# A change to a kernel

A Trainium2 kernel in Tile. Each change is traced through the code before it is run; then its result is given, and at the end why.

## The inputs

From the reference program:

~~~python
kernel_name = 'mk_xattn_seq_d1_seqx_r2_4a6faf'
~~~

The reference program's inputs, by name, type and shape:

~~~text
x: float32 [2, 2048, 512]
ctx_1024: float32 [2, 77, 512]
L0_xattn_enc_in_w: float32 [1536, 512]
L0_xattn_enc_in_b: float32 [1536]
L0_xattn_enc_out_w: float32 [512, 512]
L0_xattn_enc_out_b: float32 [512]
L0_xattn_enc_ff1_w: float32 [2048, 512]
L0_xattn_enc_ff1_b: float32 [2048]
L0_xattn_enc_ff2_w: float32 [512, 2048]
L0_xattn_enc_ff2_b: float32 [512]
L0_xattn_enc_n1_s: float32 [512]
L0_xattn_enc_n1_b: float32 [512]
L0_xattn_enc_n2_s: float32 [512]
L0_xattn_enc_n2_b: float32 [512]
L0_xattn_enc_rel: float32 [256, 16]
L0_xattn_dec_sa_in_w: float32 [1536, 512]
L0_xattn_dec_sa_in_b: float32 [1536]
L0_xattn_dec_sa_out_w: float32 [512, 512]
L0_xattn_dec_sa_out_b: float32 [512]
L0_xattn_dec_ca_in_w: float32 [1536, 512]
L0_xattn_dec_ca_in_b: float32 [1536]
L0_xattn_dec_ca_out_w: float32 [512, 512]
L0_xattn_dec_ca_out_b: float32 [512]
L0_xattn_dec_ff1_w: float32 [2048, 512]
L0_xattn_dec_ff1_b: float32 [2048]
L0_xattn_dec_ff2_w: float32 [512, 2048]
L0_xattn_dec_ff2_b: float32 [512]
L0_xattn_dec_n1_s: float32 [512]
L0_xattn_dec_n1_b: float32 [512]
L0_xattn_dec_n2_s: float32 [512]
L0_xattn_dec_n2_b: float32 [512]
L0_xattn_dec_n3_s: float32 [512]
L0_xattn_dec_n3_b: float32 [512]
L0_xattn_dec_rel_self: float32 [256, 16]
L0_xattn_dec_rel_cross: float32 [256, 16]
~~~

## The kernel

This version passes the check below. Parts that the changes do not touch are left out, as marked.

~~~python
import math
from contextlib import ExitStack
import concourse.bass as bass
import concourse.tile as tile
from concourse import mybir
from concourse.bass import ts
from concourse.masks import make_identity
from concourse._compat import with_exitstack
F32 = mybir.dt.float32
AF = mybir.ActivationFunctionType
ALU = mybir.AluOpType
AX = mybir.AxisListType
PSUM = bass.MemoryType.PSUM
DRAM = bass.MemoryType.DRAM
P = 128
B, T, S, D = 2, 2048, 77, 512
H, HD, DFF = 16, 32, 2048
NC = D // P
NF = DFF // P
HC = P // HD
MB = 512
NMB = T // MB
TB = MB // P
EPS = 1e-6
# ... lines 25 to 31 stand in the diff
    ("dec_n3_s", D), ("dec_n3_b", D),
    ("enc_in_b", 3 * D), ("dec_sa_in_b", 3 * D), ("dec_ca_in_b", 3 * D),
    ("enc_ff1_b", DFF), ("dec_ff1_b", DFF),
]
_COL, NVEC = {}, 0
for _n, _w in _VECS:
    _COL[_n] = NVEC
    NVEC += _w // P
_ROWS = ["enc_bv", "enc_out_b", "enc_ff2_b", "sa_bv", "dec_sa_out_b", "ca_bv", "dec_ca_out_b", "dec_ff2_b"]
LT = 384
RB = 32
NREL = 2 * P - 1
@with_exitstack
def tile_encoder_decoder(ctx: ExitStack, tc: tile.TileContext, ins, out):
    nc = tc.nc
    x, src = ins["x"], ins["ctx_1024"]
    out_rows = out.rearrange("b (m t p) d -> b m p t d", p=P, t=TB)
    x_rows = x.rearrange("b (m t p) d -> b m p t d", p=P, t=TB)
    def wchunk(name, c0, n=D):
        return ins[name][:, c0 : c0 + n].rearrange("(c p) o -> p c o", p=P)
    const = ctx.enter_context(tc.tile_pool(name="const", bufs=1))
    dram = ctx.enter_context(tc.tile_pool(name="dram", bufs=1, space=DRAM))
    ident = const.tile([P, P], F32, name="ident")
    make_identity(nc, ident)
    mhalf = const.tile([P, TB], F32, name="mhalf")
# ... lines 57 to 64 stand in the diff
    def bcast_row(pool, name):
        t = pool.tile([P, D], F32, name=f"row_{name}", tag=f"row_{name}")
        i = _ROWS.index(name)
        nc.sync.dma_start(t, ins["rows"][i : i + 1, :].to_broadcast([P, D]))
        return t
    tz = []
    with tc.tile_pool(name="rel", bufs=1) as rp:
        rel = rp.tile([H, 3, NREL], F32, name="rel")
        nc.sync.dma_start(rel, ins["rel"].rearrange("m h u -> h m u"))
        v = rp.tile([H, 3, LT], F32, name="v")
        nc.vector.memset(v, 0.0)
        for m in range(3):
            nc.vector.tensor_scalar(
                v[:, m, P : P + NREL], rel[:, m, :], rel[:, m, 0:1], None, ALU.subtract
            )
        nc.vector.memset(v[:, 1, 2 * P : LT], NEG)
        for m in range(3):
            z = dram.tile([H, RB + 1, LT], F32, name=f"tz{m}", tag=f"tz{m}")
            nc.sync.dma_start(z[:, :RB, :], v[:, m : m + 1, :].to_broadcast([H, RB, LT]))
            tz.append(z)
    def bias_tile(dst, m, nq, nk, off):
        flat = tz[m].rearrange("h b t -> h (b t)")
        for r0 in range(0, nq, RB):
            n = min(RB, nq - r0)
            o = off - r0
            skew = flat[:, o : o + RB * (LT - 1)].rearrange("h (b u) -> b h u", u=LT - 1)
            nc.sync.dma_start(dst[r0 : r0 + n], skew[:n, :, :nk])
    def layernorm(sb, sm, xs, npart):
        n = len(xs)
        st = sm.tile([P, TB, 6], F32, name="bnst", tag="bnst")
        mv = sm.tile([P, TB, 2], F32, name="bnmv", tag="bnmv")
        for i, xi in enumerate(xs):
            nc.vector.bn_stats(st[:npart, i, :], xi)
            nc.vector.bn_aggr(mv[:npart, i, :], st[:npart, i, :])
        ve = sm.tile([P, TB], F32, name="ve", tag="ve")
        nc.vector.tensor_scalar_add(ve[:npart, :n], mv[:npart, :n, 1], EPS)
        rs = sm.tile([P, TB], F32, name="rstd", tag="rstd")
        nc.gpsimd.tensor_tensor(rs[:npart, :n], ve[:npart, :n], mhalf[:npart, :n], ALU.pow)
        for i, xi in enumerate(xs):
            xn = sb.tile([P, D], F32, name="xn", tag="xn", bufs=2)[:npart]
            nc.vector.tensor_scalar(
                xn, xi, mv[:npart, i, 0:1], rs[:npart, i : i + 1], ALU.subtract, ALU.mult
            )
            yield i, xn
    def transposed(ps, tag, xn, npart, dst, scale=None, bias=None):
        pt = ps.tile([P, NC, P], F32, name="pt_" + tag, tag=tag)
        for c in range(NC):
            nc.tensor.transpose(pt[:, c, :npart], xn[:, ts(c, P)], ident[:npart, :npart])
        if scale is None:
            nc.vector.tensor_copy(dst, pt[:, :, :npart])
            return
        for c in range(NC):
            if c % 2:
                nc.scalar.activation(
                    dst[:, c, :], pt[:, c, :npart], AF.Identity, bias=vec(bias, c), scale=vec(scale, c)
                )
            else:
                nc.vector.tensor_scalar(
                    dst[:, c, :], pt[:, c, :npart], vec(scale, c), vec(bias, c), ALU.mult, ALU.add
                )
    def project(ps, tag, w, xT, n, done, nout=NC):
        for o in range(nout):
            mm = ps.tile([P, MB], F32, name="pr_" + tag, tag=tag)
            for c in range(NC):
                nc.tensor.matmul(
                    mm[:, :n], w[:, c, ts(o, P)], xT[:, c, :n], start=(c == 0), stop=(c == NC - 1)
                )
            done(o, mm[:, :n])
    def rows_of(ps, tag, xT, w, nrow, nch=NC):
        mm = ps.tile([P, D], F32, name="ro_" + tag, tag=tag)
        for c in range(nch):
            nc.tensor.matmul(mm[:nrow, :], xT[:, c, :], w[:, c, :], start=(c == 0), stop=(c == nch - 1))
        return mm[:nrow, :]
    def q_done(dst, name):
        def done(o, mm):
            nc.vector.tensor_scalar(dst[:, o, : mm.shape[1]], mm, vec(name, o), SCALE, ALU.add, ALU.mult)
        return done
    def k_done(dst, name):
        def done(o, mm):
            nc.scalar.activation(dst[:, o, : mm.shape[1]], mm, AF.Identity, bias=vec(name, NC + o))
        return done
    def relu_done(dst, name):
        def done(o, mm, f0=0):
            f = f0 + o
            d = dst[:, f, : mm.shape[1]]
            if f % 2:
                nc.scalar.activation(d, mm, AF.Relu, bias=vec(name, f))
            else:
                nc.vector.tensor_scalar(d, mm, vec(name, f), 0.0, ALU.add, ALU.max)
        return done
    def short_attention(sb, sm, ps, qT, kT, v, nq, bias, dst):
        sc = ps.tile([P, HC, 512], F32, name="sc", tag="sc", bufs=1)
        for g in range(NC):
            for r in range(HC):
                rows = slice(r * HD, (r + 1) * HD)
                nc.tensor.matmul(
                    sc[:nq, r, ts(g, S)], qT[rows, g, :], kT[rows, g, :], start=True, stop=True
                )
        s4 = sc[:nq, :, : NC * S].rearrange("p r (g k) -> p r g k", k=S)
        pr = sb.tile([P, HC, NC, S], F32, name="pr", tag="pr", bufs=2)
        prq = pr[:nq]
        if bias is not None:
            nc.vector.tensor_tensor(prq, s4, bias.rearrange("p (g r) k -> p r g k", r=HC), ALU.add)
            s4 = prq
        mx = sm.tile([P, HC, NC], F32, name="mx4", tag="mx4")
        nc.vector.tensor_reduce(mx[:nq], s4, AX.X, ALU.max)
        wide = [nq, HC, NC, S]
        nc.vector.tensor_tensor(prq, s4, mx[:nq, :, :, None].to_broadcast(wide), ALU.subtract)
        nc.scalar.activation(prq, prq, AF.Exp)
        su = sm.tile([P, HC, NC], F32, name="su4", tag="su4")
        nc.vector.tensor_reduce(su[:nq], prq, AX.X, ALU.add)
        ri = sm.tile([P, HC, NC], F32, name="ri4", tag="ri4")
        nc.vector.reciprocal(ri[:nq], su[:nq])
        nc.gpsimd.tensor_tensor(prq, prq, ri[:nq, :, :, None].to_broadcast(wide), ALU.mult)
        ot = ps.tile([P, NC, P], F32, name="ot", tag="ot", bufs=1)
        for g in range(NC):
            pt = ps.tile([S, HC, P], F32, name="pt", tag="pt", bufs=1)
            for r in range(HC):
                nc.tensor.transpose(pt[:, r, :nq], pr[:nq, r, g, :], ident[:nq, :nq])
            pts = sb.tile([S, HC, P], F32, name="pts", tag="pts", bufs=3)
            if g % 2:
                nc.vector.tensor_copy(pts[:, :, :nq], pt[:, :, :nq])
            else:
                nc.scalar.copy(pts[:, :, :nq], pt[:, :, :nq])
            for r in range(HC):
                h = g * HC + r
                nc.tensor.matmul(
                    ot[r * HD : (r + 1) * HD, g, :nq], v[:, ts(h, HD)], pts[:, r, :nq],
# ... lines 193 to 428 stand in the diff
        tc.tile_pool(name="bsm", bufs=3) as sm,
        tc.tile_pool(name="bps", bufs=2, space=PSUM) as ps,
        tc.manual_schedule(),
    ):
        w_q = bw.tile([P, NC, D], F32, name="w_q")
# ... lines 434 to 439 stand in the diff
            for t, y in enumerate(ys):
                nc.sync.dma_start(y, y1[b][m][:, t, :])
            return ys
        def norm_steps(ys, n, row, tag, nT):
            st = sm.tile([P, TB, 6], F32, name="bnst", tag="bnst")
            mv = sm.tile([P, TB, 2], F32, name="bnmv", tag="bnmv")
            ve = sm.tile([P, TB], F32, name="ve", tag="ve")
            rs = sm.tile([P, TB], F32, name="rstd", tag="rstd")
            for t, y in enumerate(ys):
                nc.vector.bn_stats(st[:, t, :], y)
                nc.vector.bn_aggr(mv[:, t, :], st[:, t, :])
                if t % 2:
                    yield
            nc.vector.tensor_scalar_add(ve, mv[:, :, 1], EPS)
            nc.gpsimd.tensor_tensor(rs, ve, mhalf, ALU.pow)
            yield
            for t, y in enumerate(ys):
                xn = sb.tile([P, D], F32, name="xn", tag="xn", bufs=2)
                nc.vector.tensor_scalar(xn, y, mv[:, t, 0:1], rs[:, t : t + 1], ALU.subtract, ALU.mult)
                nc.gpsimd.tensor_tensor(y, y, row, ALU.add)
                yield
                pt = ps.tile([P, NC, P], F32, name="pt_n", tag=tag)
                for c in range(NC):
                    nc.tensor.transpose(pt[:, c, :], xn[:, ts(c, P)], ident)
                yield
                for c in range(NC):
                    d = nT[:, c, ts(t, P)]
                    sc, bi = vec(f"dec_{n}_s", c), vec(f"dec_{n}_b", c)
                    if c % 2:
                        nc.scalar.activation(d, pt[:, c, :], AF.Identity, bias=bi, scale=sc)
                    else:
                        nc.vector.tensor_scalar(d, pt[:, c, :], sc, bi, ALU.mult, ALU.add)
        def attend_steps(b, i, q, y):
            kT, v = ckT[:, :, ts(b, S)], cv[:, b, :]
            pr = sb.tile([P, HC, NC, S], F32, name="pr", tag="pr", bufs=2)
            mx = sm.tile([P, HC, NC], F32, name="mx4", tag="mx4")
            su = sm.tile([P, HC, NC], F32, name="su4", tag="su4")
            ri = sm.tile([P, HC, NC], F32, name="ri4", tag="ri4")
            for r0 in range(0, HC, 2):
                rr = slice(r0, r0 + 2)
                sc = ps.tile([P, 2, 512], F32, name="sc", tag="sc", bufs=1)
# ... lines 481 to 505 left out
            ot = ps.tile([P, NC, P], F32, name="ot", tag="ot", bufs=1)
# ... lines 507 to 514 left out
                pt = ps.tile([S, HC, P], F32, name="pt", tag="pt", bufs=1)
# ... lines 516 to 520 left out
                pts = sb.tile([S, HC, P], F32, name="pts", tag="pts", bufs=3)
# ... lines 522 to 529 left out
            oT = sb.tile([P, NC, P], F32, name="oT", tag="oT", bufs=2)
# ... lines 531 to 535 left out
        def cross_steps(b, m, ys, nT3):
            nT = sb.tile([P, NC, MB], F32, name="nT", tag="nT", bufs=1)
            yield from norm_steps(ys, "n2", bo, "cm", nT)
            qT = sb.tile([P, NC, MB], F32, name="qT", tag="qT")
            for o in range(NC):
# ... lines 541 to 544 left out
                q_done(qT, "dec_ca_in_b")(o, mm)
            going = []
            todo = [
                attend_steps(b, m * TB + t, qT[:, :, ts(t, P)], ys[t]) for t in range(TB)
            ]
            tick = 0
            while todo or going:
                if todo and tick % 8 == 0:
                    going.append(todo.pop(0))
                going = [g for g in going if next(g, going) is not going]
                tick += 1
                yield
            yield from norm_steps(ys, "n3", b2, "cm", nT3)
        def forward_groups(b, m, ys, nT):
            hT = sb.tile([P, NF, MB], F32, name="hT", tag="hT")
            done = relu_done(hT, "dec_ff1_b")
            for f in range(NF):
                mm = ps.tile([P, MB], F32, name="ff1", tag="mm")
                for c in range(NC):
                    nc.tensor.matmul(mm, w_1[:, c, ts(f, P)], nT[:, c, :], start=(c == 0), stop=(c == NC - 1))
                done(f, mm)
                yield
            for t in range(TB):
                mm = ps.tile([P, D], F32, name="ff2", tag="mm")
                for f in range(NF):
                    nc.tensor.matmul(mm, hT[:, f, ts(t, P)], w_2[:, f, :], start=(f == 0), stop=(f == NF - 1))
                    if f % NC == NC - 1 and f < NF - 1:
                        yield
                nc.vector.tensor_tensor(ys[t], mm, ys[t], ALU.add)
                nc.sync.dma_start(out_rows[b, m, :, t, :], ys[t])
                yield
# ... lines 576 to 581 stand in the diff
            bias_tile(cb[i], 2, P, S, 255 - P * i)
        nc.sync.dma_start(w_o, wchunk("dec_ca_out_wT", 0))
        nc.sync.dma_start(w_1, wchunk("dec_ff1_wT", 0, DFF))
        nc.sync.dma_start(w_2, ins["dec_ff2_wT"].rearrange("(c p) o -> p c o", p=P))
        CROSS, GROUPS = 72, NF + TB * NC
        def new_nT3():
            return sb.tile([P, NC, MB], F32, name="nT3", tag="nT3", bufs=2)
        nT3 = new_nT3()
        for _ in cross_steps(*steps[0], ys, nT3):
            pass
        for n, (b, m) in enumerate(steps):
            cur, nT = ys, nT3
            side = iter(())
            if n + 1 < len(steps):
                ys, nT3 = new_y(*steps[n + 1]), new_nT3()
                side = cross_steps(*steps[n + 1], ys, nT3)
            taken = 0
            for k, _ in enumerate(forward_groups(b, m, cur, nT)):
                while taken < (k + 1) * CROSS // GROUPS:
                    next(side, None)
                    taken += 1
            for _ in side:
                pass
def _laid_out(inputs):
    import numpy as np
    g = {k.removeprefix("L0_xattn_"): np.asarray(v) for k, v in inputs.items()}
    arrays = {"x": g["x"], "ctx_1024": g["ctx_1024"]}
    for n in ("enc_in_w", "enc_out_w", "enc_ff1_w", "enc_ff2_w", "dec_sa_in_w", "dec_sa_out_w",
              "dec_ca_in_w", "dec_ca_out_w", "dec_ff1_w", "dec_ff2_w"):
        arrays[n + "T"] = g[n].T
    arrays["vecs"] = np.concatenate([g[n].reshape(-1, P).T for n, _ in _VECS], axis=1)
    values = {"enc_bv": g["enc_in_b"][2 * D :], "sa_bv": g["dec_sa_in_b"][2 * D :], "ca_bv": g["dec_ca_in_b"][2 * D :]}
# ... lines 614 to 618 left out
def kernel(**inputs):
# ... lines 620 to 622 left out
    arrays, ins = {}, {}
    for name, a in _laid_out(inputs).items():
        arrays[f"in_{name}_dram"] = a
        ins[name] = nc.dram_tensor(
            f"in_{name}_dram", a.shape, mybir.dt.from_np(a.dtype), kind="ExternalInput"
        ).ap()
# ... lines 629 to 633 left out
~~~

## The check

Each version is built for the chip and then run in the instruction-level simulator with its race detector on. The run must end, and the outputs must be finite and agree with the reference within bounds. A version can fail by a data race, a semaphore race, a deadlock, NaN or inf, wrong values, a read of memory that it has not written, or a refusal by the build. The simulator fills memory that was never written with NaN and refuses most reads of bytes that still belong to an earlier tile. Tile gives a tile its slot at its first write; tiles of one tag take their slots in the order in which the code first writes them, while other ready work may be reordered; a deadlock over slots is found when the kernel is built.

## Change 1, to the kernel above

~~~diff
--- before.py
+++ after.py
@@ -25,7 +25,6 @@
 SCALE = 1.0 / math.sqrt(HD)
 NEG = -1e30
 LOWEST = -3.0e38
-GH = 2
 _VECS = [
     ("enc_n1_s", D), ("enc_n1_b", D), ("enc_n2_s", D), ("enc_n2_b", D),
     ("dec_n1_s", D), ("dec_n1_b", D), ("dec_n2_s", D), ("dec_n2_b", D),
@@ -57,8 +56,8 @@
     nc.gpsimd.memset(mhalf, -0.5)
     vecs = const.tile([P, NVEC], F32, name="vecs")
     nc.sync.dma_start(vecs, ins["vecs"])
-    ckT = const.tile([P, NC, B * S], F32, name="ckT")
-    cv = const.tile([S, B, D], F32, name="cv")
+    ckT_d = dram.tile([P, NC, B * S], F32, name="ckT_d")
+    cv_d = dram.tile([S, B, D], F32, name="cv_d")
     def vec(name, i):
         c = _COL[name] + i
         return vecs[:, c : c + 1]
@@ -193,236 +192,401 @@
                     start=True, stop=True,
                 )
         nc.scalar.copy(dst, ot[:, :, :nq])
-    with tc.tile_pool(name="saw", bufs=1) as saw:
-        w_sa = saw.tile([P, NC, 3 * D], F32, name="w_sa")
-        w_sao = saw.tile([P, NC, D], F32, name="w_sao")
-        with (
-            tc.tile_pool(name="ew", bufs=6) as ew,
-            tc.tile_pool(name="esb", bufs=1) as sb,
-            tc.tile_pool(name="esm", bufs=2) as sm,
-            tc.tile_pool(name="eps", bufs=2, space=PSUM) as ps,
-        ):
-            NS = B * S
-            def weight(view):
-                w = ew.tile([P, NC, D], F32, name="w", tag="w")
-                nc.sync.dma_start(w, view)
-                return w
-            e = sb.tile([S, B, D], F32, name="e")
-            nc.sync.dma_start(e, src.rearrange("b s d -> s b d"))
-            wq = weight(wchunk("enc_in_wT", 0))
-            wk = weight(wchunk("enc_in_wT", D))
-            wv = weight(wchunk("enc_in_wT", 2 * D))
-            bv = bcast_row(sb, "enc_bv")
-            bo = bcast_row(sb, "enc_out_b")
-            b2 = bcast_row(sb, "enc_ff2_b")
-            cbv = bcast_row(sb, "ca_bv")
-            eb = sb.tile([S, H, S], F32, name="eb")
-            bias_tile(eb, 0, S, S, 255)
-            def normed(n):
-                nT = sb.tile([P, NC, NS], F32, name="nT", tag="nT", bufs=2)
-                for b, xn in layernorm(sb, sm, [e[:, b, :] for b in range(B)], S):
-                    transposed(ps, "mm", xn, S, nT[:, :, ts(b, S)], f"enc_{n}_s", f"enc_{n}_b")
-                return nT
-            def add_row(row):
-                for b in range(B):
-                    nc.gpsimd.tensor_tensor(e[:, b, :], e[:, b, :], row[:S], ALU.add)
-            def add_back(b, mm):
-                nc.vector.tensor_tensor(e[:, b, :], mm, e[:, b, :], ALU.add)
-            nT = normed("n1")
-            qT = sb.tile([P, NC, NS], F32, name="qT")
-            kT = sb.tile([P, NC, NS], F32, name="kT")
-            project(ps, "mm", wq, nT, NS, q_done(qT, "enc_in_b"))
-            project(ps, "mm", wk, nT, NS, k_done(kT, "enc_in_b"))
-            vv = sb.tile([S, B, D], F32, name="vv")
+    with (
+        tc.tile_pool(name="ew", bufs=6) as ew,
+        tc.tile_pool(name="esb", bufs=1) as sb,
+        tc.tile_pool(name="esm", bufs=2) as sm,
+        tc.tile_pool(name="eps", bufs=2, space=PSUM) as ps,
+    ):
+        NS = B * S
+        def weight(view):
+            w = ew.tile([P, NC, D], F32, name="w", tag="w")
+            nc.sync.dma_start(w, view)
+            return w
+        e = sb.tile([S, B, D], F32, name="e")
+        nc.sync.dma_start(e, src.rearrange("b s d -> s b d"))
+        wq = weight(wchunk("enc_in_wT", 0))
+        wk = weight(wchunk("enc_in_wT", D))
+        wv = weight(wchunk("enc_in_wT", 2 * D))
+        bv = bcast_row(sb, "enc_bv")
+        bo = bcast_row(sb, "enc_out_b")
+        b2 = bcast_row(sb, "enc_ff2_b")
+        cbv = bcast_row(sb, "ca_bv")
+        eb = sb.tile([S, H, S], F32, name="eb")
+        bias_tile(eb, 0, S, S, 255)
+        def normed(n):
+            nT = sb.tile([P, NC, NS], F32, name="nT", tag="nT", bufs=2)
+            for b, xn in layernorm(sb, sm, [e[:, b, :] for b in range(B)], S):
+                transposed(ps, "mm", xn, S, nT[:, :, ts(b, S)], f"enc_{n}_s", f"enc_{n}_b")
+            return nT
+        def add_row(row):
             for b in range(B):
-                mm = rows_of(ps, "mm", nT[:, :, ts(b, S)], wv, S)
-                nc.vector.tensor_tensor(vv[:, b, :], mm, bv[:S], ALU.add)
-            wo = weight(wchunk("enc_out_wT", 0))
-            w1 = [weight(wchunk("enc_ff1_wT", i * D)) for i in range(DFF // D)]
-            add_row(bo)
-            oT = sb.tile([P, NC, NS], F32, name="oT")
+                nc.gpsimd.tensor_tensor(e[:, b, :], e[:, b, :], row[:S], ALU.add)
+        def add_back(b, mm):
+            nc.vector.tensor_tensor(e[:, b, :], mm, e[:, b, :], ALU.add)
+        nT = normed("n1")
+        qT = sb.tile([P, NC, NS], F32, name="qT")
+        kT = sb.tile([P, NC, NS], F32, name="kT")
+        project(ps, "mm", wq, nT, NS, q_done(qT, "enc_in_b"))
+        project(ps, "mm", wk, nT, NS, k_done(kT, "enc_in_b"))
+        vv = sb.tile([S, B, D], F32, name="vv")
+        for b in range(B):
+            mm = rows_of(ps, "mm", nT[:, :, ts(b, S)], wv, S)
+            nc.vector.tensor_tensor(vv[:, b, :], mm, bv[:S], ALU.add)
+        wo = weight(wchunk("enc_out_wT", 0))
+        w1 = [weight(wchunk("enc_ff1_wT", i * D)) for i in range(DFF // D)]
+        add_row(bo)
+        oT = sb.tile([P, NC, NS], F32, name="oT")
+        for b in range(B):
+            short_attention(
+                sb, sm, ps, qT[:, :, ts(b, S)], kT[:, :, ts(b, S)], vv[:, b, :], S, eb, oT[:, :, ts(b, S)]
+            )
+            add_back(b, rows_of(ps, "mm", oT[:, :, ts(b, S)], wo, S))
+        nT = normed("n2")
+        add_row(b2)
+        hT = sb.tile([P, NF, NS], F32, name="hT")
+        done = relu_done(hT, "enc_ff1_b")
+        for i, w in enumerate(w1):
+            project(ps, "mm", w, nT, NS, lambda o, mm, i=i: done(o, mm, i * NC))
+        w2 = [
+            weight(ins["enc_ff2_wT"][i * D : (i + 1) * D, :].rearrange("(c p) o -> p c o", p=P))
+            for i in range(DFF // D)
+        ]
+        mms = [ps.tile([P, D], F32, name=f"ff2_{b}", tag="mm") for b in range(B)]
+        for i, w in enumerate(w2):
             for b in range(B):
-                short_attention(
-                    sb, sm, ps, qT[:, :, ts(b, S)], kT[:, :, ts(b, S)], vv[:, b, :], S, eb, oT[:, :, ts(b, S)]
+                for c in range(NC):
+                    nc.tensor.matmul(
+                        mms[b][:S, :], hT[:, i * NC + c, ts(b, S)], w[:, c, :],
+                        start=(i == 0 and c == 0), stop=(i == len(w2) - 1 and c == NC - 1),
+                    )
+        for b in range(B):
+            add_back(b, mms[b][:S, :])
+        wk = weight(wchunk("dec_ca_in_wT", D))
+        wv = weight(wchunk("dec_ca_in_wT", 2 * D))
+        mT = sb.tile([P, NC, NS], F32, name="mT")
+        ckT = sb.tile([P, NC, NS], F32, name="ckT")
+        cv = sb.tile([S, B, D], F32, name="cv")
+        for b in range(B):
+            transposed(ps, "mm", e[:, b, :], S, mT[:, :, ts(b, S)])
+        project(ps, "mm", wk, mT, NS, k_done(ckT, "dec_ca_in_b"))
+        for b in range(B):
+            mm = rows_of(ps, "mm", mT[:, :, ts(b, S)], wv, S)
+            nc.vector.tensor_tensor(cv[:, b, :], mm, cbv[:S], ALU.add)
+        nc.sync.dma_start(ckT_d, ckT)
+        nc.sync.dma_start(cv_d, cv)
+    y1 = [
+        [dram.tile([P, TB, D], F32, name=f"y1_{b}_{m}", tag=f"y1_{b}_{m}") for m in range(NMB)]
+        for b in range(B)
+    ]
+    with (
+        tc.tile_pool(name="ac", bufs=1) as ac,
+        tc.tile_pool(name="asb", bufs=1) as sb,
+        tc.tile_pool(name="asm", bufs=3) as sm,
+        tc.tile_pool(name="aps", bufs=1, space=PSUM) as ps,
+        tc.manual_schedule(),
+    ):
+        kT = ac.tile([P, NC, T], F32, name="kT")
+        vv = ac.tile([P, T // P, D], F32, name="vv")
+        bv = bcast_row(ac, "sa_bv")
+        bo = bcast_row(ac, "dec_sa_out_b")
+        heads = ac.tile([H, NC, P], F32, name="heads")
+        nc.gpsimd.memset(heads, 1.0)
+        flat = heads.rearrange("h g c -> h (g c)")
+        nc.gpsimd.affine_select(
+            out=flat, in_=flat, compare_op=ALU.is_ge, fill=0.0, base=0,
+            pattern=[[1, D]], channel_multiplier=-HD,
+        )
+        nc.gpsimd.affine_select(
+            out=flat, in_=flat, compare_op=ALU.is_ge, fill=0.0, base=HD - 1,
+            pattern=[[-1, D]], channel_multiplier=HD,
+        )
+        def bank():
+            return ps.tile([P, 512], F32, name="s", tag="s", bufs=7)
+        def rows4(r):
+            return slice(r * HD, (r + 1) * HD)
+        nTs, qTs, ots, sums_of = {}, {}, {}, {}
+        wbig, xs, xr = {}, {}, {}
+        def small_w(c0):
+            w = sb.tile([P, NC, P], F32, name="wqk", tag="wqk", bufs=3)
+            nc.sync.dma_start(w, wchunk("dec_sa_in_wT", c0, P))
+            return w
+        def big_w(kind, b, m):
+            if wbig.get("is") != (kind, b, m):
+                w = sb.tile([P, NC, D], F32, name="wbig", tag="wbig")
+                nc.sync.dma_start(
+                    w, wchunk("dec_sa_in_wT", 2 * D) if kind == "v" else wchunk("dec_sa_out_wT", 0)
                 )
-                add_back(b, rows_of(ps, "mm", oT[:, :, ts(b, S)], wo, S))
-            nT = normed("n2")
-            add_row(b2)
-            hT = sb.tile([P, NF, NS], F32, name="hT")
-            done = relu_done(hT, "enc_ff1_b")
-            for i, w in enumerate(w1):
-                project(ps, "mm", w, nT, NS, lambda o, mm, i=i: done(o, mm, i * NC))
-            w2 = [
-                weight(ins["enc_ff2_wT"][i * D : (i + 1) * D, :].rearrange("(c p) o -> p c o", p=P))
-                for i in range(DFF // D)
-            ]
-            mms = [ps.tile([P, D], F32, name=f"ff2_{b}", tag="mm") for b in range(B)]
-            for i, w in enumerate(w2):
-                for b in range(B):
-                    for c in range(NC):
-                        nc.tensor.matmul(
-                            mms[b][:S, :], hT[:, i * NC + c, ts(b, S)], w[:, c, :],
-                            start=(i == 0 and c == 0), stop=(i == len(w2) - 1 and c == NC - 1),
-                        )
-            for b in range(B):
-                add_back(b, mms[b][:S, :])
-            wk = weight(wchunk("dec_ca_in_wT", D))
-            wv = weight(wchunk("dec_ca_in_wT", 2 * D))
-            nc.sync.dma_start(w_sa, wchunk("dec_sa_in_wT", 0, 3 * D))
-            nc.sync.dma_start(w_sao, wchunk("dec_sa_out_wT", 0))
-            mT = sb.tile([P, NC, NS], F32, name="mT")
-            for b in range(B):
-                transposed(ps, "mm", e[:, b, :], S, mT[:, :, ts(b, S)])
-            project(ps, "mm", wk, mT, NS, k_done(ckT, "dec_ca_in_b"))
-            for b in range(B):
-                mm = rows_of(ps, "mm", mT[:, :, ts(b, S)], wv, S)
-                nc.vector.tensor_tensor(cv[:, b, :], mm, cbv[:S], ALU.add)
-        y1 = [
-            [dram.tile([P, TB, D], F32, name=f"y1_{b}_{m}", tag=f"y1_{b}_{m}") for m in range(NMB)]
-            for b in range(B)
-        ]
-        with (
-            tc.tile_pool(name="ac", bufs=1) as ac,
-            tc.tile_pool(name="asb", bufs=1) as sb,
-            tc.tile_pool(name="asm", bufs=2) as sm,
-            tc.tile_pool(name="aps", bufs=4, space=PSUM) as ps,
-        ):
-            bias = ac.tile([P, H, 2 * P], F32, name="bias")
-            bias_tile(bias, 1, P, 2 * P, 127)
-            bv = bcast_row(ac, "sa_bv")
-            bo = bcast_row(ac, "dec_sa_out_b")
-            heads = ac.tile([H, NC, P], F32, name="heads")
-            nc.gpsimd.memset(heads, 1.0)
-            flat = heads.rearrange("h g c -> h (g c)")
-            nc.gpsimd.affine_select(
-                out=flat, in_=flat, compare_op=ALU.is_ge, fill=0.0, base=0,
-                pattern=[[1, D]], channel_multiplier=-HD,
-            )
-            nc.gpsimd.affine_select(
-                out=flat, in_=flat, compare_op=ALU.is_ge, fill=0.0, base=HD - 1,
-                pattern=[[-1, D]], channel_multiplier=HD,
-            )
-            kT = ac.tile([P, NC, T], F32, name="kT")
-            vv = ac.tile([P, T // P, D], F32, name="vv")
-            def new_x(b, m):
-                xts = [sb.tile([P, D], F32, name="xt", tag="xt", bufs=6) for _ in range(TB)]
-                for t, xt in enumerate(xts):
-                    nc.sync.dma_start(xt, x_rows[b, m, :, t, :])
-                return xts
-            def qkv(m, xts):
-                nT = sb.tile([P, NC, MB], F32, name="nT", tag="nT")
-                for t, xn in layernorm(sb, sm, xts, P):
-                    transposed(ps, "s", xn, P, nT[:, :, ts(t, P)], "dec_n1_s", "dec_n1_b")
-                    nc.gpsimd.tensor_tensor(xts[t], xts[t], bo, ALU.add)
-                qT = sb.tile([P, NC, MB], F32, name="qT", tag="qT")
-                project(ps, "s", w_sa[:, :, 0:D], nT, MB, q_done(qT, "dec_sa_in_b"))
-                project(ps, "s", w_sa[:, :, D : 2 * D], nT, MB, k_done(kT[:, :, ts(m, MB)], "dec_sa_in_b"))
-                for t in range(TB):
-                    mm = rows_of(ps, "s", nT[:, :, ts(t, P)], w_sa[:, :, 2 * D : 3 * D], P)
-                    nc.vector.tensor_tensor(vv[:, m * TB + t, :], mm, bv, ALU.add)
-                return qT
-            def scores(qT, i, h0, sums):
-                qc = ts(i % TB, P)
-                near = max(0, i - 1) * P
-                width = (i + 1) * P
-                pieces = [(near, width - near)] + [(k, min(512, near - k)) for k in range(0, near, 512)]
-                prs = [sb.tile([P, T], F32, name="p", tag="p", bufs=5) for _ in range(GH)]
-                mx = sm.tile([P, GH, 8], F32, name="mx", tag="mx")
-                for n, (k0, kn) in enumerate(pieces):
-                    for j in range(GH):
-                        h = h0 + j
-                        rows = slice((h % HC) * HD, (h % HC + 1) * HD)
-                        s = ps.tile([P, 512], F32, name="s", tag="s")
-                        nc.tensor.matmul(
-                            s[:, :kn], qT[rows, h // HC, qc], kT[rows, h // HC, k0 : k0 + kn],
-                            start=True, stop=True,
-                        )
-                        top = mx[:, j, n : n + 1]
-                        if n == 0:
-                            nc.vector.tensor_tensor_reduce(
-                                prs[j][:, k0 : k0 + kn], s[:, :kn], bias[:, h, 2 * P - kn : 2 * P],
-                                1.0, LOWEST, ALU.add, ALU.max, accum_out=top,
-                            )
-                        else:
-                            nc.vector.tensor_scalar(
-                                prs[j][:, k0 : k0 + kn], s[:, :kn], 1.0, None, ALU.mult, ALU.max,
-                                accum_out=top,
-                            )
-                nm = sm.tile([P, GH], F32, name="nm", tag="nm")
-                nc.vector.tensor_reduce(nm, mx[:, :, : len(pieces)], AX.X, ALU.max, negate=True)
-                for j in range(GH):
+                wbig["is"], wbig["w"] = (kind, b, m), w
+            return wbig["w"]
+        def q_job(b, m, g):
+            def run(w):
+                mm = bank()
+                for c in range(NC):
+                    nc.tensor.matmul(mm, w[:, c, :], nTs[b, m][:, c, :], start=(c == 0), stop=(c == NC - 1))
+                q = sb.tile([P, MB], F32, name="q", tag="q", bufs=3)
+                nc.vector.tensor_scalar(q, mm, vec("dec_sa_in_b", g), SCALE, ALU.add, ALU.mult)
+                qTs[b, m, g] = q
+            return lambda: small_w(g * P), run
+        def k_job(b, m, g):
+            def run(w):
+                mm = bank()
+                for c in range(NC):
+                    nc.tensor.matmul(mm, w[:, c, :], nTs[b, m][:, c, :], start=(c == 0), stop=(c == NC - 1))
+                nc.scalar.activation(
+                    kT[:, g, ts(m, MB)], mm, AF.Identity, bias=vec("dec_sa_in_b", NC + g)
+                )
+            return lambda: small_w(D + g * P), run
+        def v_job(b, m, t):
+            def run(w):
+                mm = bank()
+                for c in range(NC):
+                    nc.tensor.matmul(
+                        mm, nTs[b, m][:, c, ts(t, P)], w[:, c, :], start=(c == 0), stop=(c == NC - 1)
+                    )
+                nc.vector.tensor_tensor(vv[:, m * TB + t, :], mm, bv, ALU.add)
+            return lambda: big_w("v", b, m), run
+        def out_job(b, m, t):
+            def run(w):
+                x1 = xr.pop((b, m, t))
+                mm = bank()
+                for c in range(NC):
+                    nc.tensor.matmul(
+                        mm, ots[b, m, c][:, ts(t, P)], w[:, c, :], start=(c == 0), stop=(c == NC - 1)
+                    )
+                nc.vector.tensor_tensor(x1, mm, x1, ALU.add)
+                nc.sync.dma_start(y1[b][m][:, t, :], x1)
+            return lambda: big_w("o", b, m), run
+        def residual(b, m, t):
+            x1 = xr[b, m, t] = sb.tile([P, D], F32, name="xr", tag="xr", bufs=2)
+            nc.sync.dma_start(x1, x_rows[b, m, :, t, :])
+            nc.gpsimd.tensor_tensor(x1, x1, bo, ALU.add)
+        def norm_load(b, m, t):
+            x1 = sb.tile([P, D], F32, name="xt", tag="xt", bufs=2)
+            nc.sync.dma_start(x1, x_rows[b, m, :, t, :])
+            xs[b, m, t] = x1
+        def norm_stats(b, m, t):
+            x1 = xs[b, m, t]
+            st = sm.tile([P, 6], F32, name="bnst", tag="bnst")
+            mv = sm.tile([P, 2], F32, name="bnmv", tag="bnmv")
+            nc.vector.bn_stats(st, x1)
+            nc.vector.bn_aggr(mv, st)
+            rs = sm.tile([P, 2], F32, name="rstd", tag="rstd")
+            nc.vector.tensor_scalar_add(rs[:, 0:1], mv[:, 1:2], EPS)
+            nc.gpsimd.tensor_tensor(rs[:, 1:2], rs[:, 0:1], mhalf[:, 0:1], ALU.pow)
+            xs[b, m, t] = x1, mv, rs
+        def norm_turn(b, m, t):
+            x1, mv, rs = xs.pop((b, m, t))
+            if t == 0:
+                nTs[b, m] = sb.tile([P, NC, MB], F32, name="nT", tag="nT")
+            nT = nTs[b, m]
+            xn = sb.tile([P, D], F32, name="xn", tag="xn")
+            nc.vector.tensor_scalar(xn, x1, mv[:, 0:1], rs[:, 1:2], ALU.subtract, ALU.mult)
+            pt = bank()
+            for c in range(NC):
+                nc.tensor.transpose(pt[:, ts(c, P)], xn[:, ts(c, P)], ident)
+            for c in range(NC):
+                d = nT[:, c, ts(t, P)]
+                sc, bi = vec("dec_n1_s", c), vec("dec_n1_b", c)
+                if c % 2:
+                    nc.scalar.activation(d, pt[:, ts(c, P)], AF.Identity, bias=bi, scale=sc)
+                else:
+                    nc.vector.tensor_scalar(d, pt[:, ts(c, P)], sc, bi, ALU.mult, ALU.add)
+        def pieces(i):
+            n = i + 1
+            if n % 4 == 1 and n > 1:
+                sizes = [4] * ((n - 5) // 4) + [3, 2]
+            else:
+                sizes = [4] * (n // 4) + ([n % 4] if n % 4 else [])
+            out, k0 = [], 0
+            for s in sizes:
+                out.append((k0, s))
+                k0 += s
+            return out
+        units = [(b, m, g, t) for b in range(B) for m in range(NMB) for g in range(NC) for t in range(TB)]
+        parts = [pieces(m * TB + t) for b, m, g, t in units]
+        state = {}
+        biases = {}
+        def load_bias(b, m, g):
+            bi = sb.tile([P, HC, 2 * P], F32, name="bias", tag="bias", bufs=2)
+            flat = tz[1].rearrange("h b t -> h (b t)")[g * HC : (g + 1) * HC]
+            for r0 in range(0, P, RB):
+                o = P - 1 - r0
+                skew = flat[:, o : o + RB * (LT - 1)].rearrange("h (b u) -> b h u", u=LT - 1)
+                nc.sync.dma_start(bi[r0 : r0 + RB], skew[:, :, : 2 * P])
+            biases[b, m, g] = bi
+        def scores(n, j):
+            b, m, g, t = units[n]
+            i = m * TB + t
+            if j == 0:
+                st = state[n] = {
+                    "p": [sb.tile([P, T], F32, name="p", tag="p", bufs=8) for _ in range(HC)],
+                    "mx": sm.tile([P, HC, 8], F32, name="mx", tag="mx"),
+                    "nm": sm.tile([P, HC], F32, name="nm", tag="nm"),
+                    "col": 0,
+                }
+                if t == 0:
+                    sums_of[b, m, g] = sm.tile([P, TB, HC], F32, name="sums", tag="sums")
+            st = state[n]
+            k0, kn = parts[n][j]
+            last = j == len(parts[n]) - 1
+            q = qTs[b, m, g]
+            banks = [bank() for _ in range(HC)]
+            for r in range(HC):
+                nc.tensor.matmul(
+                    banks[r][:, : kn * P], q[rows4(r), ts(t, P)], kT[rows4(r), g, k0 * P : (k0 + kn) * P],
+                    start=True, stop=True,
+                )
+            far = max(0, kn - 2) if last else kn
+            col = st["col"]
+            for r in range(HC):
+                p, s, c = st["p"][r], banks[r], col
+                if far:
+                    nc.vector.tensor_scalar(
+                        p[:, k0 * P : (k0 + far) * P], s[:, : far * P], 1.0, None, ALU.mult, ALU.max,
+                        accum_out=st["mx"][:, r, c : c + 1],
+                    )
+                    c += 1
+                if last:
+                    w = (kn - far) * P
+                    nc.vector.tensor_tensor_reduce(
+                        p[:, (i + 1) * P - w : (i + 1) * P], s[:, far * P : kn * P],
+                        biases[b, m, g][:, r, 2 * P - w :], 1.0, LOWEST, ALU.add, ALU.max,
+                        accum_out=st["mx"][:, r, c : c + 1],
+                    )
+                    c += 1
+                    nm = st["nm"][:, r : r + 1]
+                    nc.vector.tensor_reduce(nm, st["mx"][:, r, :c], AX.X, ALU.max, negate=True)
                     nc.scalar.activation(
-                        prs[j][:, :width], prs[j][:, :width], AF.Exp, bias=nm[:, j : j + 1],
-                        accum_out=sums[:, h0 + j : h0 + j + 1],
+                        p[:, : (i + 1) * P], p[:, : (i + 1) * P], AF.Exp, bias=nm,
+                        accum_out=sums_of[b, m, g][:, t, r : r + 1],
                     )
-                return prs
-            evacuated = [0]
-            def values(prs, i, h0, ot):
-                nb = i + 1
-                for k0 in range(0, nb, 2):
-                    kb = min(2, nb - k0)
-                    pt = ps.tile([P, 2, GH, P], F32, name="pt", tag="pt", bufs=2)
-                    for k in range(kb):
-                        for j in range(GH):
-                            nc.tensor.transpose(pt[:, k, j, :], prs[j][:, ts(k0 + k, P)], ident)
-                    pts = sb.tile([P, 2, GH, P], F32, name="pts", tag="pts", bufs=3)
-                    if evacuated[0] % 2:
-                        nc.vector.tensor_copy(pts[:, :kb], pt[:, :kb])
+            st["col"] = c
+        def turn(n, j):
+            k0, kn = parts[n][j]
+            p = state[n]["p"]
+            pn = len(parts[n])
+            got = {}
+            if j == 0:
+                order = [[(r, k) for k in range(kn)] for r in range(HC)]
+            else:
+                order = [[(r, k) for r in range(HC)] for k in range(kn)]
+            for o, group in enumerate(order):
+                pt = bank()
+                pts = sb.tile([P, HC, P], F32, name="pts", tag="pts", bufs=6)
+                for x, (r, k) in enumerate(group):
+                    nc.tensor.transpose(pt[:, ts(x, P)], p[r][:, ts(k0 + k, P)], ident)
+                    got[r, k] = pts[:, x, :]
+                w = len(group) * P
+                if j == pn - 1 and (pn > 1 or o % 2):
+                    nc.vector.tensor_copy(pts[:, : len(group), :], pt[:, :w])
+                else:
+                    nc.scalar.copy(pts[:, : len(group), :], pt[:, :w])
+            state[n]["pts"] = got
+        def values(n, j):
+            b, m, g, t = units[n]
+            k0, kn = parts[n][j]
+            if t == 0 and j == 0:
+                state["ot"] = ps.tile([P, TB, P], F32, name="ot", tag="ot", bufs=1)
+            ot = state["ot"]
+            nb = m * TB + t + 1
+            got = state[n]["pts"]
+            for k in range(kn):
+                for r in range(HC):
+                    nc.tensor.matmul(
+                        ot[rows4(r), t, :], vv[:, k0 + k, ts(g * HC + r, HD)], got[r, k],
+                        start=(k0 + k == 0), stop=(k0 + k == nb - 1),
+                    )
+            if t == TB - 1 and j == len(parts[n]) - 1:
+                o = sb.tile([P, TB * P], F32, name="oT", tag="oT", bufs=6)
+                nc.scalar.copy(o, ot)
+                ots[b, m, g] = o
+        def divide(b, m, g):
+            ri = sm.tile([P, TB * HC], F32, name="ri", tag="ri", bufs=2)
+            nc.vector.reciprocal(ri, sums_of[b, m, g])
+            yield
+            rt = bank()
+            nc.tensor.transpose(rt[: TB * HC, :P], ri, ident)
+            riT = sm.tile([TB * HC, P], F32, name="riT", tag="riT", bufs=1)
+            nc.vector.tensor_copy(riT, rt[: TB * HC, :P])
+            yield
+            rb = bank()
+            for t in range(TB):
+                nc.tensor.matmul(rb[:, ts(t, P)], heads[:, t, :], riT, start=True, stop=True)
+            nc.vector.tensor_tensor(ots[b, m, g], rb, ots[b, m, g], ALU.mult)
+        blocks = [(b, m) for b in range(B) for m in range(NMB)]
+        NU = NC * TB
+        jobs = {n: [] for n in range(-1, len(units) + NU)}
+        light = {n: [] for n in range(-1, len(units) + NU)}
+        for x, (b, m) in enumerate(blocks):
+            u = x * NU
+            first = m == 0
+            jobs[u if first else max(u - 3, -1)].append(v_job(b, m, 0))
+            jobs[u + 1 if first else u - 2].append(v_job(b, m, 1))
+            jobs[u + 1].append(v_job(b, m, 2))
+            jobs[u + 2].append(v_job(b, m, 3))
+            jobs[max(u - 5, -1)].append(q_job(b, m, 0))
+            jobs[max(u - 4, -1)].append(k_job(b, m, 0))
+            jobs[max(u - 1, -1)].append(q_job(b, m, 1))
+            jobs[u].append(k_job(b, m, 1))
+            for g, at in ((2, 3), (3, 5)):
+                jobs[u + at].append(q_job(b, m, g))
+                jobs[u + at + 1].append(k_job(b, m, g))
+            for t in range(TB):
+                jobs[u + NU + 7 + t].append(out_job(b, m, t))
+                light[u + NU + 6 + t].append(lambda b=b, m=m, t=t: residual(b, m, t))
+                if x:
+                    light[u - NU + 5 + t].append(lambda b=b, m=m, t=t: norm_load(b, m, t))
+                    light[u - NU + 6 + t].append(lambda b=b, m=m, t=t: norm_stats(b, m, t))
+                    light[u - NU + 7 + t].append(lambda b=b, m=m, t=t: norm_turn(b, m, t))
+            for g in range(NC):
+                d = divide(b, m, g)
+                for k in range(3):
+                    light[u + g * TB + TB + k].append(lambda d=d: next(d, None))
+                at = u + g * TB - 3
+                light[max(at, -1)].append(lambda b=b, m=m, g=g: load_bias(b, m, g))
+        for t in range(TB):
+            norm_load(0, 0, t)
+            norm_stats(0, 0, t)
+            norm_turn(0, 0, t)
+        queue = [job for n in sorted(jobs) for job in jobs[n]]
+        loaded = []
+        def load_next():
+            if len(loaded) < len(queue):
+                loaded.append(queue[len(loaded)][0]())
+        load_next()
+        load_next()
+        ran = [0]
+        def slot(n):
+            for f in light[n]:
+                f()
+            for _, run in jobs[n]:
+                run(loaded[ran[0]])
+                ran[0] += 1
+                load_next()
+        slot(-1)
+        for j in range(len(parts[0])):
+            scores(0, j)
+        scores(1, 0)
+        end = len(units)
+        for n in range(end):
+            slot(n)
+            pn = len(parts[n])
+            for j in range(pn):
+                turn(n, j)
+                if n + 1 < end:
+                    nx = len(parts[n + 1])
+                    if j < pn - 1:
+                        if j + 1 < nx:
+                            scores(n + 1, j + 1)
                     else:
-                        nc.scalar.copy(pts[:, :kb], pt[:, :kb])
-                    evacuated[0] += 1
-                    for k in range(kb):
-                        for j in range(GH):
-                            h = h0 + j
-                            r = h % HC
-                            nc.tensor.matmul(
-                                ot[r * HD : (r + 1) * HD, h // HC, :],
-                                vv[:, k0 + k, ts(h, HD)], pts[:, k, j, :],
-                                start=(k0 + k == 0), stop=(k0 + k == nb - 1),
-                            )
-            def finish(b, i, xt, ot, sums):
-                ri = sm.tile([P, H], F32, name="ri", tag="ri")
-                nc.vector.reciprocal(ri, sums)
-                rt = ps.tile([P, 512], F32, name="rt", tag="s")
-                nc.tensor.matmul(rt[:H, :P], ri, ident, start=True, stop=True)
-                riT = sm.tile([H, P], F32, name="riT", tag="riT")
-                nc.vector.tensor_copy(riT, rt[:H, :P])
-                rb = ps.tile([P, NC, P], F32, name="rb", tag="s")
-                for g in range(NC):
-                    nc.tensor.matmul(rb[:, g, :], heads[:, g, :], riT, start=True, stop=True)
-                oT = sb.tile([P, NC, P], F32, name="oT", tag="oT")
-                nc.scalar.copy(oT, rb)
-                nc.vector.tensor_tensor(oT, ot, oT, ALU.mult)
-                mm = rows_of(ps, "s", oT, w_sao, P)
-                t = i % TB
-                nc.vector.tensor_tensor(xt, mm, xt, ALU.add)
-                nc.sync.dma_start(y1[b][i // TB][:, t, :], xt)
-            steps = [(b, m) for b in range(B) for m in range(NMB)]
-            xts = new_x(*steps[0])
-            last = None
-            ended = None
-            for n, (b, m) in enumerate(steps):
-                cur = xts
-                qT = qkv(m, cur)
-                if n + 1 < len(steps):
-                    xts = new_x(*steps[n + 1])
-                for t in range(TB):
-                    i = m * TB + t
-                    sums = sm.tile([P, H], F32, name="sums", tag="sums")
-                    ot = ps.tile([P, NC, P], F32, name="ot", tag="ot", bufs=2)
-                    for h0 in range(0, H, GH):
-                        prs = scores(qT, i, h0, sums)
-                        if last is not None:
-                            values(*last)
-                        last = (prs, i, h0, ot)
-                        if ended is not None and h0 == GH:
-                            finish(*ended)
-                            ended = None
-                    ended = (b, i, cur[t], ot, sums)
-                if m == NMB - 1:
-                    values(*last)
-                    finish(*ended)
-                    last = ended = None
+                        for k in range(pn, nx):
+                            scores(n + 1, k)
+                        if n + 2 < end:
+                            scores(n + 2, 0)
+                values(n, j)
+        for n in range(end, end + NU):
+            slot(n)
     with (
         tc.tile_pool(name="bw", bufs=1) as bw,
         tc.tile_pool(name="bsb", bufs=1) as sb,
@@ -434,6 +598,8 @@
         w_o = bw.tile([P, NC, D], F32, name="w_o")
         w_1 = bw.tile([P, NC, DFF], F32, name="w_1")
         w_2 = bw.tile([P, NF, D], F32, name="w_2")
+        ckT = bw.tile([P, NC, B * S], F32, name="ckT")
+        cv = bw.tile([S, B, D], F32, name="cv")
         cb = [bw.tile([P, H, S], F32, name=f"cb{i}") for i in range(2)]
         def new_y(b, m):
             ys = [sb.tile([P, D], F32, name="y", tag="y", bufs=8) for _ in range(TB)]
@@ -576,6 +742,8 @@
         steps = [(b, m) for b in range(B) for m in range(NMB)]
         ys = new_y(*steps[0])
         nc.sync.dma_start(w_q, wchunk("dec_ca_in_wT", 0))
+        nc.sync.dma_start(ckT, ckT_d)
+        nc.sync.dma_start(cv, cv_d)
         bo = bcast_row(bw, "dec_ca_out_b")
         b2 = bcast_row(bw, "dec_ff2_b")
         for i in range(2):
~~~

### Trace

1. Hunks in order.
   - `GH` is dropped.
   - `ckT`/`cv` in `const` become the DRAM tiles `ckT_d`/`cv_d`.
   - The encoder loses the `saw` pool. It computes `ckT`/`cv` in `esb` and stores them.
   - Self-attention is rewritten under `manual_schedule`: tag `s` bufs=7, `ot` bufs=1, weights through `wqk` (3) and `wbig` (1), and a job table.
   - The last phase allocates `ckT`/`cv` in `bw` and loads them.

2. Moved names. `project(..., k_done(ckT, ...))` and the `cv` loop write the encoder tiles. `nc.sync.dma_start(ckT_d, ckT)` and its twin then store all of both. `dma_start(ckT, ckT_d)` fills the `bw` tile before `cross_steps` runs. `attend_steps` closes over `ckT`, and the name is rebound to the `bw` tile before any call. The DMA that reads DRAM depends on the earlier DRAM write through the tile, so Tile supplies the semaphore wait. `GH` has no use left in the printed lines. Closed.

3. PSUM space: `s` takes 7 banks and `ot` takes 1 ([P,4,128] fp32 = 2048 bytes), so 8 of 8. Nothing else is open there.

4. SBUF in the attention phase, bytes per partition.
   - `ac`: kT 32768, vv 32768, bv and bo 4096, heads 2048, which is 71680.
   - `sb`: wqk 6144, wbig 8192, q 6144, xr 4096, xt 4096, nT 8192, xn 2048, bias 8192, p 65536, pts 12288, oT 12288, which is 137216.
   - `sm`, with rows padded to 32: 96+96+96+384+96+192+128+512 = 1600.
   - `const`: ident 512, mhalf 32, vecs 108 columns = 432, which is 976.
   
   The total is 211472. The Trainium skill (SBUF) gives about 208 KiB usable, 212992. It fits by 1520 bytes. The last phase gains in `bw` exactly what `const` lost.

5. Does the one-slot `wbig` get rewritten while an older reader is still to be issued? Load L is issued after job L-2 runs. For a non-first block at u the queue is q0 (u-5), k0 (u-4), v0 (u-3), v1 (u-2), q1 (u-1), k1 (u), v2 (u+1), v3 (u+2), q2, k2, q3, k3 (u+3 to u+6), o0..o3 of the previous block (u+7..u+10), then the next q0 at u+11. Between v3 and o0 stand four jobs. Between o3 and the next v0 stand q0 and k0, so v0's load is issued after q0 ran, hence after o3. With x=4, v0 comes at 64, after o3 of block 2 at 58. With x=0 to 1, the v load follows q0 at 11, after v3 at 2. `wqk` holds at most two live of three. No cycle.

6. `q` bufs=3: writes at u-5, u-1, u+3, u+5; last reads in units u+2, u+6, u+10, u+14. At u+5 q1, q2, q3 live. At u+11 the next q0 takes q1's slot, free since u+6. `nT` bufs=1: rewritten from slot u+7, while the last reader k3 ran at u+6. All four turns end at u+10 and q0 reads at u+11. Both close.

7. `p` bufs=8: `scores(n + 2, 0)` comes after `turn(n, last)`, the last read of unit n's four tiles, so two units live. `xt`: slot u+7 runs turn(0), stats(1), load(2) in append order, so the slot is free. `xr`: residual(2) at u+8 follows out(0) at u+7. `oT` bufs=6: the next block's g=0 and g=1 make six by the end of u+23 (u here the older block); g=2 comes at the end of u+27, after out jobs at u+23..26. `bias` bufs=2: loaded at 4g-3, last used in unit 4g+2, slot taken again at 4g+5. `sums`: written from 4g-2, read at 4g+4, three slots. `pts`: at most four per turn, read by `values` before the next turn.

8. Are all scores issued before their turn? Unit 0 has one piece, unit 1 one; `scores(1, 0)` is early, then unit 0 issues `scores(2, 0)`. Middle: n=5 blocks give [3,2], n=9 gives [4,3,2], n=16 gives [4,4,4,4]. With pn < nx the tail loop covers pn..nx-1; with pn > nx the guard `j + 1 < nx` stops. The last piece holds two blocks unless i=0, so the two-block bias is whole, and far plus w covers all of p. `mx` uses at most five of eight columns, and `:c` reads only written ones.

9. Producers before consumers: k0 at u-4 and scores(u) from unit u-2; k1 at u against u+2; k2 at u+4 against u+6; k3 at u+6 against u+10. At x=0, q0, k0, q1 sit in slot -1, before `scores(0, 0)`; v0 is in slot 0, before `values(0, 0)`, and v3 in slot 2 for unit 3. For batch 1, k0 overwrites kT's g=0 columns at slot 60, when units 60 to 63 read g=3 only; v0 waits until 64.

10. PSUM accumulation. `ot[rows4(r), t, :]` starts once per (r, t), and column t finishes before t+1 starts in the same quadrant. Per the Trainium skill (PSUM), a start clears bits, not data, in that bank and quadrant, so finished columns stay. Score matmuls of different row tiles use separate `banks[r]`, so the skill's warning about row tiles in one bank is met.

11. `divide`: ri column t*4+r becomes riT row t*4+r; `heads[:, t, :]` is one at h = 4t + c//32, so rb matches ots. It ends at u+18 for g=3; out jobs begin at u+23. Last block: outs at end+7..10, within the end+NU slots.

12. Operands: `reciprocal(ri, sums_of[...])`, `scalar.copy(o, ot)` and the `pts` copies pair 2-D with 3-D views of equal element counts (16, 512, w). Counts agree and walks are in the same order. GpSimd touches only SBUF; each VectorE op takes at most one PSUM input.

13. `load_bias`: o = 127 - r0; the largest element read is 127+31*383+255 = 12255, below the 12288 written per head. Head slice g*4..g*4+3 matches r.

14. Weighing: every one-slot tag and every cross-unit read closed by count. The riskiest access is the `wbig` reload, closed by two or more jobs between kinds. What remains is the 1520-byte margin and the mixed-rank copies. The forecast is a pass.

Verdict before the run: it passes the check (chance of passing: 84 in 100).

### Result

The version passed the check. It also gave the right result on a Trainium2 chip.

## Why change 1 passed

A near version deadlocked:

~~~text
DeadlockException: Deadlock detected!
Tile xr_2810 (needed by I-2811, InstDMACopy from kernel.py::352) is waiting for a slot of tag 'xr' (without tag= or offset=, a tile's tag is its name) of pool 'asb' (bufs=1); all of that tag's slots are held by xr_2677.
Tile s_3200 (needed by I-3204, InstMatmult from kernel.py::437) is waiting for a slot of tag 's' (without tag= or offset=, a tile's tag is its name) of pool 'aps' (bufs=7); all of that tag's slots are held by s_3114, s_3147, s_3148, s_3149, s_3150, s_3180, s_3187.
If the tiles on a line above must be live at the same time, raise bufs= for their tag or give some of them another tag.
  line 798, in kernel: with tile.TileContext(nc) as tc:
~~~

From that version to this one:

~~~diff
--- before.py
+++ after.py
@@ -348,11 +348,6 @@
             return lambda: big_w("v", b, m), run
         def out_job(b, m, t):
-            def load():
-                x1 = sb.tile([P, D], F32, name="xr", tag="xr", bufs=1)
-                nc.sync.dma_start(x1, x_rows[b, m, :, t, :])
-                return big_w("o", b, m), x1
-            def run(loaded):
-                w, x1 = loaded
-                nc.gpsimd.tensor_tensor(x1, x1, bo, ALU.add)
+            def run(w):
+                x1 = xr.pop((b, m, t))
                 mm = bank()
                 for c in range(NC):
@@ -362,5 +357,9 @@
                 nc.vector.tensor_tensor(x1, mm, x1, ALU.add)
                 nc.sync.dma_start(y1[b][m][:, t, :], x1)
-            return load, run
+            return lambda: big_w("o", b, m), run
+        def residual(b, m, t):
+            x1 = xr[b, m, t] = sb.tile([P, D], F32, name="xr", tag="xr", bufs=2)
+            nc.sync.dma_start(x1, x_rows[b, m, :, t, :])
+            nc.gpsimd.tensor_tensor(x1, x1, bo, ALU.add)
         def norm_load(b, m, t):
             x1 = sb.tile([P, D], F32, name="xt", tag="xt", bufs=2)
@@ -536,4 +535,5 @@
             for t in range(TB):
                 jobs[u + NU + 7 + t].append(out_job(b, m, t))
+                light[u + NU + 6 + t].append(lambda b=b, m=m, t=t: residual(b, m, t))
                 if x:
                     light[u - NU + 5 + t].append(lambda b=b, m=m, t=t: norm_load(b, m, t))
~~~

The easiest place to break was `xr`. Residual loads and `y1` stores share the sync queue, and in the near version the `xr` loads were issued ahead of the jobs that free their slots.

In the near version, `load_next()` issued job L's load after job L-2 ran. So o1's `xr` DMA stood ahead of o0's `nc.sync.dma_start(y1[b][m][:, t, :], x1)`. With `bufs=1` that load needs the slot which only the store frees, and the store waits behind it. The message gives xr_2810 waiting on xr_2677; that these are o1 and o0 is likely. The full `s` banks are likely a consequence, through later loads stuck on that queue.

This version moves the load into `residual`, one slot before its `out_job`, and sets `bufs=2`. Light work precedes jobs in a slot: residual(1) and then out(0) run at u+23, and residual(2) at u+24, after out(0)'s store was issued. Every store that a load needs precedes it.

The rule comes from the message together with the code order: a load must not be queued ahead of the store that frees its slot. That `manual_schedule` keeps program order is inferred from the message.

The trace in hindsight. Step 7 decided it: "residual(2) at u+8 follows out(0) at u+7", counted from the following block's u, with two `xr` slots.

Step 14 is false in "closed by two or more jobs between kinds": block 6's o3 and block 7's o0 are adjacent in the queue, so that `wbig` reload is issued in slot 121, before o3 in slot 122. Step 5 leaves this case out. It holds because o3's matmuls, which free the slot, read only `ots` and the old weights and need no load queued behind the reload; o3's residual, too, was queued earlier in slot 121. Step 14's "every one-slot tag" is also too wide: no step counts the slot reuse of `xn`, `riT` or `ot`.

Step 4 is false in "1520 bytes": `vecs` padded to 32 is 448, so the total is 211488, and of the about 212,800 usable about 1,300 remain.

The build settles the space margin and the mixed-rank operands of step 12.

To carry over. When loads are issued ahead of jobs under a manual schedule, check for each tag that the store or read freeing the slot is issued before the load that needs it, or stands on another engine's queue where neither it nor anything ahead of it on that queue depends on anything queued behind that load.
